# A change to a kernel

A Trainium2 kernel in Tile for eight cores. Each change is traced through the code before it is run; then its result is given, and at the end why.

## The inputs

From the reference program:

~~~python
kernel_name = 'mk_vit_tower_d1_tok_img768_r4_dad0ba'
~~~

The reference program's inputs, by name, type and shape, before any split over the cores:

~~~text
x: bfloat16 [16, 128, 192, 1]
L0_tok_dw_w: bfloat16 [192, 1, 7, 1]
L0_tok_pw_w: bfloat16 [192, 192]
L0_tok_pw_b: bfloat16 [192]
L0_tok_ln_g: bfloat16 [192]
L0_tok_ln_b: bfloat16 [192]
L0_attn_W_attn: bfloat16 [192, 576]
L0_attn_b_attn: bfloat16 [576]
L0_attn_W_proj: bfloat16 [192, 192]
L0_attn_b_proj: bfloat16 [192]
L0_ffn_Wr: bfloat16 [192, 8]
L0_ffn_w1: bfloat16 [8, 192, 768]
L0_ffn_w3: bfloat16 [8, 192, 768]
L0_ffn_w2: bfloat16 [8, 768, 192]
L0_ffn_s1: bfloat16 [192, 768]
L0_ffn_s3: bfloat16 [192, 768]
L0_ffn_s2: bfloat16 [768, 192]
~~~

## The kernel

This version passes the check below.

~~~python
import numpy as np
import ml_dtypes
import concourse.bass as bass
import concourse.tile as tile
from concourse import mybir
from contextlib import ExitStack
F32 = mybir.dt.float32
BF = mybir.dt.bfloat16
ALU = mybir.AluOpType
ACTF = mybir.ActivationFunctionType
AX = mybir.AxisListType
NE = 8
INNER = 768
D = 192
P = 128
CAP = 640
NEG = -1.0e30
SL = 120
HX = (2 * P - SL) // 2
def input_shard_spec():
    return {"x": (("core_a", "core_b", "hbm"), None, None, None)}
def _consts():
    tri = (np.arange(P)[:, None] < np.arange(P)[None, :]).astype(np.float64)
    ones = np.ones((P, P))
    mask = np.where(np.arange(P)[None, :] <= np.arange(P)[:, None], 0.0, NEG)
    iota = np.tile(np.repeat(np.arange(SL), NE)[None, :].astype(np.float64), (P, 1))
    rest = np.tile(np.arange(SL, 2 * P)[None, :].astype(np.float64), (P, 1))
    c1 = np.concatenate([mask, mask, mask, tri, ones], axis=1)
    return c1.astype(ml_dtypes.bfloat16), iota.astype(ml_dtypes.bfloat16), rest.astype(ml_dtypes.bfloat16)
def kernel(tc: tile.TileContext, ins: dict, outs: list) -> None:
    nc = tc.nc
    V, S, T, G = nc.vector, nc.scalar, nc.tensor, nc.gpsimd
    out = outs[0]
    ins = {k: v[tuple(slice(None) for _ in v.shape)] for k, v in ins.items()}
    x = ins["x"]
    c1_np, iota_np, rest_np = _consts()
    cb_d = nc.inline_tensor(c1_np, name="cbf")
    io_d = nc.inline_tensor(iota_np, name="ciota")
    rest_d = nc.inline_tensor(rest_np, name="crest")
    idb_d = nc.inline_tensor(np.eye(P).astype(ml_dtypes.bfloat16), name="cidb")
    idf_d = nc.inline_tensor(np.eye(P, dtype=np.float32), name="cidf")
    with ExitStack() as st:
        cp = st.enter_context(tc.sbuf_pool(name="const", bufs=1))
        wp = st.enter_context(tc.sbuf_pool(name="wts", bufs=1))
        ap_ = st.enter_context(tc.sbuf_pool(name="acts", bufs=1))
        wk = st.enter_context(tc.sbuf_pool(name="work", bufs=4))
        ps = st.enter_context(tc.psum_pool(name="ps", bufs=1))
        def psS(shape, dt=F32, name="pS"):
            return ps.tile(shape, dt, tag="S", bufs=4, name=name)
        def psT(shape, dt=F32, name="pT"):
            return ps.tile(shape, dt, tag="T", bufs=2, name=name)
        def psO(shape, dt=F32, name="pO"):
            return ps.tile(shape, dt, tag="O", bufs=2, name=name)
        zeros = cp.tile([P, 512], BF, name="zeros")
        V.memset(zeros[:], 0.0)
        first = cp.tile([P, 2], BF, name="first")
        S.activation(first[:], zeros[:, 0:2], ACTF.Exp)
        x_sb = cp.tile([P, 2, D], BF, name="x_sb")
        nc.sync.dma_start(out=x_sb[:], in_=x[:, :, :, 0].rearrange("b l d -> l b d"))
        identt = cp.tile([P, P], BF, name="ident")
        nc.sync.dma_start(out=identt[:], in_=idb_d[:, :])
        ident = identt[:]
        dw_sb = cp.tile([96, 2, 7], BF, name="dw_sb")
        nc.sync.dma_start(out=dw_sb[:], in_=ins["L0_tok_dw_w"].rearrange("(c p) a k b -> p c (a k b)", p=96))
        pw_sb = cp.tile([96, 2, D], BF, name="pw_sb")
        nc.sync.dma_start(out=pw_sb[:], in_=ins["L0_tok_pw_w"].rearrange("(c p) d -> p c d", p=96))
        pwT = cp.tile([97, 2, D], BF, name="pwT")
        nc.sync.dma_start(out=pwT[96:97, 1, :], in_=ins["L0_tok_pw_b"].unsqueeze(0))
        gb = cp.tile([P, 2, D], BF, name="gb")
        nc.sync.dma_start(out=gb[:, 0, :], in_=ins["L0_tok_ln_g"].partition_broadcast(P))
        nc.sync.dma_start(out=gb[:, 1, :], in_=ins["L0_tok_ln_b"].partition_broadcast(P))
        wa = cp.tile([97, 2, 3 * D], BF, name="wa")
        nc.sync.dma_start(out=wa[0:96], in_=ins["L0_attn_W_attn"].rearrange("(c p) n -> p c n", p=96))
        nc.sync.dma_start(out=wa[96:97, 1, :], in_=ins["L0_attn_b_attn"].unsqueeze(0))
        cb = cp.tile([P, 5 * P], BF, name="cb")
        nc.sync.dma_start(out=cb[:], in_=cb_d[:, :])
        mask3 = cb[:, 0:3 * P]
        tri = cb[:, 3 * P:4 * P]
        ones = cb[:, 4 * P:5 * P]
        wpj = cp.tile([97, 2, D], BF, name="wpj")
        nc.sync.dma_start(out=wpj[0:96], in_=ins["L0_attn_W_proj"].rearrange("(c p) n -> p c n", p=96))
        nc.sync.dma_start(out=wpj[96:97, 1, :], in_=ins["L0_attn_b_proj"].unsqueeze(0))
        wr = cp.tile([96, 2, NE], BF, name="wr")
        nc.sync.dma_start(out=wr[:], in_=ins["L0_ffn_Wr"].rearrange("(c p) n -> p c n", p=96))
        idf = cp.tile([P, P], F32, name="idf")
        nc.sync.dma_start(out=idf[:], in_=idf_d[:, :])
        iota = cp.tile([P, SL, NE], BF, name="iota")
        nc.sync.dma_start(out=iota[:].rearrange("p a b -> p (a b)"), in_=io_d[:, :])
        s13 = wp.tile([P, 3, INNER], BF, name="s13")
        s2 = wp.tile([P, 6, D], BF, name="s2")
        nc.sync.dma_start(out=s13[0:64], in_=ins["L0_ffn_s1"].rearrange("(c p) n -> p c n", p=64))
        nc.sync.dma_start(out=s13[64:P], in_=ins["L0_ffn_s3"].rearrange("(c p) n -> p c n", p=64))
        wts = {}
        for e in range(NE):
            a_ = wp.tile([P, 3, INNER], BF, name=f"w13_{e}")
            c_ = wp.tile([P, 6, D], BF, name=f"w2_{e}")
            nc.sync.dma_start(out=a_[0:64], in_=ins["L0_ffn_w1"][e].rearrange("(c p) n -> p c n", p=64))
            nc.sync.dma_start(out=a_[64:P], in_=ins["L0_ffn_w3"][e].rearrange("(c p) n -> p c n", p=64))
            nc.sync.dma_start(out=c_[:], in_=ins["L0_ffn_w2"][e].rearrange("(c p) n -> p c n", p=P))
            wts[e] = (a_, c_)
        nc.sync.dma_start(out=s2[:], in_=ins["L0_ffn_s2"].rearrange("(c p) n -> p c n", p=P))
        rest = cp.tile([P, 2 * HX], BF, name="rest")
        nc.sync.dma_start(out=rest[:], in_=rest_d[:, :])
        nhalf = cp.tile([P, 1], F32, name="nhalf")
        G.memset(nhalf[:], -0.5)
        limit = cp.tile([P, 3], F32, name="limit")
        G.memset(limit[:], CAP - 0.25)
        G.memset(limit[:, 1:2], 2 * CAP - 2047 - 0.5)
        ebase = cp.tile([P, 2, NE], F32, name="ebase")
        G.memset(ebase[:], float(np.e))
        xT = cp.tile([96, 2, 2, 134], BF, name="xT")
        G.memset(xT[:, :, :, 0:3], 0.0)
        G.memset(xT[:, :, :, 131:134], 0.0)
        chi = [ap_.tile([97, 2, P], BF, name=f"chi{s}") for s in range(2)]
        aT = [ap_.tile([97, 2, P], BF, name=f"aT{s}") for s in range(2)]
        oT = [ap_.tile([97, 2, P], BF, name=f"oT{s}") for s in range(2)]
        v_sb = [ap_.tile([P, 12, 17], BF, name=f"v{s}") for s in range(2)]
        wap = ap_.tile([97, 2, 24, 32], BF, name="wap")
        for s in range(2):
            G.memset(chi[s][96:97, 1, :], 1.0)
        G.memset(wap[:], 0.0)
        for s in range(2):
            G.memset(aT[s][96:97, 1, :], 1.0)
            G.memset(oT[s][96:97, 1, :], 1.0)
            G.memset(v_sb[s][:, :, 16:17], 1.0)
        w3p = ap_.tile([P, 2, 4, 32], BF, name="w3p")
        oh3 = ap_.tile([P, 2, 2, 32], BF, name="oh3")
        G.memset(w3p[:], 0.0)
        G.memset(oh3[:], 0.0)
        def warm(n):
            for _ in range(n):
                T.matmul(junkb[:], lhsT=zeros[:, 0:P], rhs=zeros[:], start=True, stop=True)
        junkb = psO([P, 512], name="junkb")
        misc = psO([P, 512], name="misc")
        po = [misc[:, 204 * s:204 * s + 204].rearrange("p (h i) -> p h i", i=17) for s in range(2)]
        pw2 = misc[0:97, 424:440].rearrange("p (s e) -> p s e", s=2)
        pws = misc[0:96, 440:448]
        pp = misc[:, 448:464].rearrange("p (s e) -> p s e", s=2)
        pct = misc[:, 464:472]
        def rstd_of(mv, eps, name):
            r = wk.tile([P, 1], F32, name=name)
            V.tensor_scalar(r[:], mv[:, 1:2], float(eps), None, op0=ALU.add)
            G.tensor_tensor(r[:], r[:], nhalf[:], op=ALU.pow)
            return r
        def stats(src, name):
            st6 = wk.tile([P, 6], F32, name="st6" + name)
            mv = wk.tile([P, 2], F32, name="mv" + name)
            V.bn_stats(st6[:], src)
            V.bn_aggr(mv[:], st6[:])
            return mv
        ms = tc.manual_schedule(engines={mybir.EngineType.PE, mybir.EngineType.DVE})
        ms.__enter__()
        diag = cp.tile([96, 14, 96], BF, name="diag")
        dwv = dw_sb[:].rearrange("p c k -> p (c k)")
        warm(7)
        for c in range(2):
            V.tensor_tensor(diag[:, 7 * c:7 * c + 7, :], ident[0:96, 0:96].unsqueeze(1).to_broadcast([96, 7, 96]),
                            dwv[:, 7 * c:7 * c + 7].unsqueeze(2).to_broadcast([96, 7, 96]), op=ALU.mult)
        pxT = []
        for s in range(2):
            p_ = psT([96, 2, P], BF, name="pxT")
            for c in range(2):
                T.transpose(p_[:, c, :], x_sb[:, s, c * 96:(c + 1) * 96], ident)
            S.copy(xT[:, :, s, 3:131], p_[:])
        ppw = psT([96, 2, D], BF, name="ppw")
        for c in range(2):
            for ec in range(2):
                T.transpose(ppw[:, c, ec * 96:(ec + 1) * 96], pw_sb[:, ec, c * 96:(c + 1) * 96], ident[0:96, 0:96])
        S.copy(pwT[0:96], ppw[:])
        clo = []
        for s in range(2):
            pc = psS([96, 2, P], name="pc")
            for c in range(2):
                for k in range(7):
                    T.matmul(pc[:, c, :], lhsT=diag[:, c * 7 + k, :], rhs=xT[:, c, s, k:k + P], start=(k == 0), stop=(k == 6))
            S.copy(chi[s][0:96], pc[:])
            l = ap_.tile([96, 2, P], BF, name=f"clo{s}")
            V.tensor_tensor(l[:], pc[:], chi[s][0:96], op=ALU.subtract)
            clo.append(l)
        py = []
        for s in range(2):
            p_ = psS([P, D], name="py")
            for c in range(2):
                kk = 96 + c
                T.matmul(p_[:], lhsT=chi[s][0:kk, c, :], rhs=pwT[0:kk, c, :], start=(c == 0), stop=False)
            for c in range(2):
                T.matmul(p_[:], lhsT=clo[s][:, c, :], rhs=pwT[0:96, c, :], start=False, stop=(c == 1))
            py.append(p_)
        for c in range(2):
            kk = 96 + c
            G.tensor_copy(wap[0:kk, c, :, 0:16], wa[0:kk, c, 0:384].rearrange("p (h i) -> p h i", i=16))
        warm(10)
        mv, rs, t1, t2, h = [0, 0], [0, 0], [0, 0], [0, 0], [0, 0]
        hT, a_sb, wpTs = [0, 0], [0, 0], []
        for s in range(2):
            mv[s] = stats(py[s][:], "a")
            rs[s] = rstd_of(mv[s], 1e-6, "rs1")
            t1[s] = wk.tile([P, D], F32, name="t1")
            V.scalar_tensor_tensor(t1[s][:], py[s][:], mv[s][:, 0:1], gb[:, 0, :], op0=ALU.subtract, op1=ALU.mult)
        for s in range(2):
            t2[s] = wk.tile([P, D], F32, name="t2")
            V.scalar_tensor_tensor(t2[s][:], t1[s][:], rs[s][:], gb[:, 1, :], op0=ALU.mult, op1=ALU.add)
            h[s] = ap_.tile([P, D], F32, name=f"h{s}")
            S.activation(h[s][:], t2[s][:], ACTF.Relu)
        for s in range(2):
            mv[s] = stats(h[s][:], "b")
            rs[s] = rstd_of(mv[s], 1e-5, "rs2")
            ph = psS([96, 2, P], F32, name="ph")
            for c in range(2):
                T.transpose(ph[:, c, :], h[s][:, c * 96:(c + 1) * 96], idf[:])
            hT[s] = ap_.tile([96, 2, P], F32, name=f"hT{s}")
            S.copy(hT[s][:], ph[:])
        for s in range(2):
            a_sb[s] = wk.tile([P, D], BF, name="a_sb")
            V.tensor_scalar(a_sb[s][:], h[s][:], mv[s][:, 0:1], rs[s][:], op0=ALU.subtract, op1=ALU.mult)
        warm(4)
        for s in range(2):
            pa = psT([96, 2, P], BF, name="paT")
            for c in range(2):
                T.transpose(pa[:, c, :], a_sb[s][:, c * 96:(c + 1) * 96], ident)
            S.copy(aT[s][0:96], pa[:])
        ms.__exit__(None, None, None)
        ms = tc.manual_schedule(engines={mybir.EngineType.PE})
        ms.__enter__()
        wapf = wap[:].rearrange("p c h i -> p c (h i)")
        qs, ks = [], []
        for s in range(2):
            tl = []
            for w in range(2):
                pq = psS([P, 3, P], name="pq")
                for g in range(3):
                    for c in range(2):
                        kk = 96 + c
                        o = (3 * w + g) * P
                        T.matmul(pq[:, g, :], lhsT=wapf[0:kk, c, o:o + P], rhs=aT[s][0:kk, c, :], start=(c == 0), stop=(c == 1))
                t_ = ap_.tile([P, 3, P], BF, name=f"qk{s}{w}")
                if w == 0:
                    S.activation(t_[:], pq[:], ACTF.Copy, scale=0.25)
                else:
                    V.tensor_copy(t_[:], pq[:])
                tl.append(t_)
            qs.append(tl[0])
            ks.append(tl[1])
            pv = psT([P, D], name="pv")
            for c in range(2):
                kk = 96 + c
                T.matmul(pv[:], lhsT=aT[s][0:kk, c, :], rhs=wa[0:kk, c, 384:576], start=(c == 0), stop=(c == 1))
            S.copy(v_sb[s][:, :, 0:16], pv[:].rearrange("p (h i) -> p h i", i=16))
        for c in range(2):
            T.matmul(pws, lhsT=ones[0:96, 0:96], rhs=wr[:, c, :], start=(c == 0), stop=(c == 1))
        wc = ap_.tile([96, 2, NE], F32, name="wc")
        wch = ap_.tile([96, 2, NE], BF, name="wch")
        wcl = ap_.tile([96, 2, NE], BF, name="wcl")
        for c in range(2):
            V.scalar_tensor_tensor(wc[:, c, :], pws, -1.0 / D, wr[:, c, :], op0=ALU.mult, op1=ALU.add)
        G.tensor_copy(wch[:], wc[:])
        G.tensor_tensor(wcl[:], wc[:], wch[:], op=ALU.subtract)
        wpT = ap_.tile([96, 2, D + 1], BF, name="wpT")
        pwp = psT([96, 2, D + 2], BF, name="pwp")
        for oc in range(2):
            T.transpose(pwp[:, oc, 0:96], wpj[0:96, 0, oc * 96:(oc + 1) * 96], ident[0:96, 0:96])
            T.transpose(pwp[:, oc, 96:193], wpj[0:97, 1, oc * 96:(oc + 1) * 96], ident[0:97, 0:97])
        S.copy(wpT[:], pwp[:, :, 0:D + 1])
        warm(2)
        def router_weights():
            for c in range(2):
                m = 96 + c
                i = 0
                for oc in range(2):
                    for w_ in (wch, wcl):
                        T.matmul(pw2[0:m, c, :], lhsT=wpT[:, oc, 96 * c:96 * c + m], rhs=w_[:, oc, :], start=(i == 0), stop=(i == 3))
                        i += 1
            w2h = ap_.tile([97, 2, NE], BF, name="w2h")
            w2l = ap_.tile([97, 2, NE], BF, name="w2l")
            for c in range(2):
                m = 96 + c
                V.tensor_copy(w2h[0:m, c, :], pw2[0:m, c, :])
                V.tensor_tensor(w2l[0:m, c, :], pw2[0:m, c, :], w2h[0:m, c, :], op=ALU.subtract)
            return w2h, w2l
        fT = ap_.tile([P, 3, 2 * P], BF, name="fT")
        f_hi = ap_.tile([P, 2, 3, 2, 64], BF, name="f_hi")
        fw = [f_hi[:, s].rearrange("p c k n -> p c (k n)") for s in range(2)]
        h2h = ap_.tile([P, 2, D], BF, name="h2h")
        h2l = ap_.tile([P, 2, D], BF, name="h2l")
        rs3 = ap_.tile([P, 2], F32, name="rs3")
        def scores(s, jp):
            scs = []
            for j in (2 * jp, 2 * jp + 1):
                sc = psS([P, 3, P], name="sc")
                T.matmul(sc[:], lhsT=ident, rhs=mask3.rearrange("p (a b) -> p a b", a=3), start=True, stop=False)
                scs.append(sc)
            for g in range(3):
                for i in range(2):
                    b = 32 * (2 * jp + i)
                    T.matmul(scs[i][:, g, :], lhsT=qs[s][b:b + 16, g, :], rhs=ks[s][b:b + 16, g, :], start=False, stop=(g == 2))
            prs = []
            for i in range(2):
                nm = wk.tile([P, 3], F32, name="nm")
                V.tensor_reduce(nm[:], scs[i][:], axis=AX.X, op=ALU.max, negate=True)
                pr = wk.tile([P, 3, P], BF, name="pr")
                for g in range(3):
                    S.activation(pr[:, g, :], scs[i][:, g, :], ACTF.Exp, bias=nm[:, g:g + 1], scale=1.0)
                prs.append(pr)
            return prs
        prTs = {}
        def transposes(s, jp, prs):
            prT = []
            for i in range(2):
                pt = psT([P, 3, P], BF, name="pt")
                for g in range(3):
                    T.transpose(pt[:, g, :], prs[i][:, g, :], ident)
                t_ = wk.tile([P, 3, P], BF, name="prT")
                V.tensor_copy(t_[:], pt[:])
                prT.append(t_)
            prTs[s, jp] = prT
        def values(s, jp):
            prT = prTs[s, jp]
            for i in range(2):
                for g in range(3):
                    hd = 4 * g + 2 * jp + i
                    T.matmul(po[s][:, hd, :], lhsT=prT[i][:, g, :], rhs=v_sb[s][:, hd, :], start=True, stop=True)
        o_sbs = [None, None]
        def normalise(s):
            rr = wk.tile([P, 12], F32, name="rr")
            V.reciprocal(rr[:], po[s][:, :, 16])
            o_sb = wk.tile([P, 12, 16], BF, name="o_sb")
            V.tensor_tensor(o_sb[:], po[s][:, :, 0:16], rr[:].unsqueeze(2).to_broadcast([P, 12, 16]), op=ALU.mult)
            o_sbs[s] = o_sb
        def o_transposed(s):
            poT = psT([96, 2, P], BF, name="poT")
            of = o_sbs[s][:].rearrange("p a b -> p (a b)")
            for c in range(2):
                T.transpose(poT[:, c, :], of[:, c * 96:(c + 1) * 96], ident)
            S.copy(oT[s][0:96], poT[:])
        def logits_h(s):
            for c in range(2):
                T.matmul(pl[:, s, :], lhsT=hT[s][:, c, :], rhs=wc[:, c, :], start=(s == 0 and c == 0), stop=False)
        def logits_o(s):
            i = 0
            for w_ in (w2h, w2l):
                for c in range(2):
                    kk = 96 + c
                    T.matmul(pl[:, s, :], lhsT=oT[s][0:kk, c, :], rhs=w_[0:kk, c, :], start=False, stop=(s == 1 and i == 3))
                    i += 1
        mv3 = [None, None]
        def project_mm(s):
            pj = psT([P, D], name="pj")
            for c in range(2):
                kk = 96 + c
                T.matmul(pj[:], lhsT=oT[s][0:kk, c, :], rhs=wpj[0:kk, c, :], start=(c == 0), stop=(c == 1))
            return pj
        def residual(s, pj):
            hh = ap_.tile([P, D], F32, name=f"h2_{s}")
            V.tensor_tensor(hh[:], h[s][:], pj[:], op=ALU.add)
            G.tensor_copy(h2h[:, s, :], hh[:])
            return hh
        def var3(s, hh):
            st6 = wk.tile([P, 6], F32, name="st6c")
            mv3[s] = wk.tile([P, 2], F32, name="mvc")
            V.bn_stats(st6[:], hh[:])
            V.bn_aggr(mv3[s][:], st6[:])
        def rstd3(s, hh):
            V.tensor_scalar(rs3[:, s:s + 1], mv3[s][:, 1:2], 1e-5, None, op0=ALU.add)
            G.tensor_tensor(rs3[:, s:s + 1], rs3[:, s:s + 1], nhalf[:], op=ALU.pow)
            G.tensor_tensor(h2l[:, s, :], hh[:], h2h[:, s, :], op=ALU.subtract)
        def norm3(s, hh):
            V.tensor_scalar(f_hi[:, s, :, 0, :], hh[:].rearrange("p (c n) -> p c n", c=3), mv3[s][:, 0:1], rs3[:, s:s + 1],
                            op0=ALU.subtract, op1=ALU.mult)
            G.tensor_copy(f_hi[:, s, :, 1, :], f_hi[:, s, :, 0, :])
        def f_transposed(s):
            sl = slice(s * P, (s + 1) * P)
            pf = psT([P, 3, P], BF, name="pf")
            for c in range(3):
                T.transpose(pf[:, c, :], fw[s][:, c, :], ident)
            S.copy(fT[:, :, sl], pf[:])
        def gate_up_chunk(pg, pu, w_, ch, rhs):
            o = slice(ch * P, (ch + 1) * P)
            for c in range(3):
                T.matmul(pg, lhsT=w_[0:64, c, o], rhs=rhs(c)[0:64], start=(c == 0), stop=(c == 2))
                T.matmul(pu, lhsT=w_[64:P, c, o], rhs=rhs(c)[64:P], start=(c == 0), stop=(c == 2))
        def gate_up_mm(w_, rhs, n, halves=(0, 1), alloc=(psS, psS)):
            tiles = []
            for hf in halves:
                pg = alloc[hf]([P, 3, n], name="pg")
                pu = alloc[hf]([P, 3, n], name="pu")
                for i in range(3):
                    gate_up_chunk(pg[:, i, :], pu[:, i, :], w_, 3 * hf + i, rhs)
                tiles.append((hf, pg, pu))
            return tiles
        def gate_up_act(tiles, dst, n):
            for hf, pg, pu in tiles:
                sg = wk.tile([P, 3, n], BF, name="sg")
                S.activation(sg[:], pg[:], ACTF.Silu)
                V.tensor_tensor(dst(hf), sg[:], pu[:], op=ALU.mult)
        b0 = scores(0, 0)
        b1 = scores(0, 1)
        w2h, w2l = router_weights()
        transposes(0, 0, b0)
        b2 = scores(1, 0)
        values(0, 0)
        transposes(0, 1, b1)
        b3 = scores(1, 1)
        values(0, 1)
        normalise(0)
        transposes(1, 0, b2)
        warm(3)
        plt = psS([P, 2, NE], name="pl")
        pl = plt[:]
        o_transposed(0)
        warm(1)
        values(1, 0)
        transposes(1, 1, b3)
        logits_h(0)
        hh0 = residual(0, project_mm(0))
        warm(2)
        values(1, 1)
        normalise(1)
        var3(0, hh0)
        rstd3(0, hh0)
        logits_h(1)
        logits_o(0)
        warm(3)
        o_transposed(1)
        norm3(0, hh0)
        warm(2)
        logits_o(1)
        ms.__exit__(None, None, None)
        ms = tc.manual_schedule(engines={mybir.EngineType.PE, mybir.EngineType.DVE})
        ms.__enter__()
        m8 = ap_.tile([P, 2, 8], F32, name="m8")
        for s in range(2):
            V.max(m8[:, s, :], pl[:, s, :])
        hh1 = residual(1, project_mm(1))
        mk = ap_.tile([P, 2, NE], BF, name="mk")
        V.tensor_tensor(mk[:], pl, m8[:, :, 1:2].to_broadcast([P, 2, NE]), op=ALU.is_ge)
        warm(2)
        T.matmul(pp, lhsT=tri, rhs=mk[:], start=True, stop=False)
        T.matmul(pp[:, 1, :], lhsT=ones, rhs=mk[:, 0, :], start=False, stop=True)
        for s in range(2):
            T.matmul(pct, lhsT=ones, rhs=mk[:, s, :], start=(s == 0), stop=(s == 1))
        var3(1, hh1)
        off = ap_.tile([P, 2, NE], F32, name="off")
        V.tensor_scalar(off[:], mk[:], -1000.0, 1000.0, op0=ALU.mult, op1=ALU.add)
        rstd3(1, hh1)
        f_transposed(0)
        warm(1)
        sact = ap_.tile([P, 6, 2 * P], BF, name="sact")
        sh0 = gate_up_mm(s13, lambda c: fT[:, c, 0:P], P, (0,))
        posm = ap_.tile([P, 2, NE], BF, name="posm")
        V.tensor_tensor(posm[:], pp, off[:], op=ALU.add)
        lg = ap_.tile([P, 2, NE], F32, name="lg")
        V.tensor_copy(lg[:], pl)
        Dh = ap_.tile([P, 2, SL, NE], BF, name="Dh")
        HS = SL // 2
        def onehot(hf, s):
            V.tensor_tensor(Dh[:, s, hf * HS:(hf + 1) * HS, :], iota[:, hf * HS:(hf + 1) * HS, :],
                            posm[:, s, :].unsqueeze(1).to_broadcast([P, HS, NE]), op=ALU.is_equal)
        h2p = ap_.tile([P, 2, D], F32, name="h2p")
        ph2 = psT([P, 2, D], name="ph2")
        for s in range(2):
            for j in range(2):
                sl = slice(64 * s, 64 * s + 64)
                T.matmul(ph2[sl, j, :], lhsT=ident[:, j::2], rhs=h2h[:, s, :], start=True, stop=False)
                T.matmul(ph2[sl, j, :], lhsT=ident[:, j::2], rhs=h2l[:, s, :], start=False, stop=True)
        S.copy(h2p[:], ph2[:])
        onehot(0, 0)
        norm3(1, hh1)
        onehot(0, 1)
        onehot(1, 0)
        onehot(1, 1)
        most = wk.tile([P, 1], F32, name="most")
        V.tensor_reduce(most[:], pct, axis=AX.X, op=ALU.max)
        V.tensor_scalar(most[:], most[:], float(SL), 4096.0, op0=ALU.is_gt, op1=ALU.mult)
        lgm = wk.tile([P, 2, NE], F32, name="lgm")
        V.tensor_tensor(lgm[:], lg[:], m8[:, :, 0:1].to_broadcast([P, 2, NE]), op=ALU.subtract)
        oh = ap_.tile([P, 2, 2, NE], F32, name="oh")
        V.tensor_tensor(oh[:, :, 0, :], lg[:], m8[:, :, 0:1].to_broadcast([P, 2, NE]), op=ALU.is_equal)
        V.tensor_tensor(lgm[:], lgm[:], rs3[:].unsqueeze(2).to_broadcast([P, 2, NE]), op=ALU.mult)
        V.tensor_tensor(oh[:, :, 1, :], lg[:], m8[:, :, 1:2].to_broadcast([P, 2, NE]), op=ALU.is_equal)
        pe = wk.tile([P, 2, NE], F32, name="pe_")
        G.tensor_tensor(pe[:], ebase[:], lgm[:], op=ALU.pow)
        for q in range(3):
            G.tensor_copy(oh3[:, :, :, 8 * q:8 * q + 8], oh[:])
        xe = ap_.tile([P, 3, NE, SL], BF, name="xe")
        gate_up_act(sh0[0:1], lambda hf: sact[:, 3 * hf:3 * hf + 3, 0:P], P)
        Dhf = Dh[:].rearrange("p s a e -> p s (a e)")
        for hf in range(2):
            for c in range(3):
                px = (psO if c == 1 else psT)([P, HS, NE], name="px")
                for s in range(2):
                    T.matmul(px[:].rearrange("p a e -> p (a e)"), lhsT=fw[s][:, c, :],
                             rhs=Dhf[:, s, hf * HS * NE:(hf + 1) * HS * NE], start=(s == 0), stop=(s == 1))
                if (hf, c) == (1, 0):
                    f_transposed(1)
                (V.tensor_copy if c == 1 else S.copy)(xe[:, c, :, hf * HS:(hf + 1) * HS], px[:].rearrange("p a e -> p e a"))
        sh0 += gate_up_mm(s13, lambda c: fT[:, c, 0:P], P, (1,))
        gate_up_act(sh0[1:2], lambda hf: sact[:, 3 * hf:3 * hf + 3, 0:P], P)
        z = wk.tile([P, 2], F32, name="z")
        V.tensor_reduce(z[:], pe[:], axis=AX.X, op=ALU.add)
        pn = wk.tile([P, 2, NE], F32, name="pn")
        V.tensor_tensor(pn[:], pe[:], mk[:], op=ALU.mult)
        dn = wk.tile([P, 2], F32, name="dn")
        V.tensor_reduce(dn[:], pn[:], axis=AX.X, op=ALU.add)
        V.scalar_tensor_tensor(dn[:], z[:], 1e-9, dn[:], op0=ALU.mult, op1=ALU.max)
        V.reciprocal(dn[:], dn[:])
        Wt = ap_.tile([P, 2, NE], F32, name="Wt")
        V.tensor_tensor(Wt[:], pn[:], dn[:].unsqueeze(2).to_broadcast([P, 2, NE]), op=ALU.mult)
        r1 = wk.tile([P, 2, NE], F32, name="r1")
        V.tensor_copy(w3p[:, :, 0, 0:8], Wt[:])
        V.tensor_tensor(r1[:], Wt[:], w3p[:, :, 0, 0:8], op=ALU.subtract)
        V.tensor_copy(w3p[:, :, 0, 8:16], r1[:])
        V.tensor_tensor(w3p[:, :, 0, 16:24], r1[:], w3p[:, :, 0, 8:16], op=ALU.subtract)
        V.tensor_copy(w3p[:, :, 1:4, 0:24], w3p[:, :, 0:1, 0:24].to_broadcast([P, 2, 3, 24]))
        ms.__exit__(None, None, None)
        st.enter_context(tc.manual_schedule(engines={mybir.EngineType.PE}))
        wtmp = ap_.tile([P, 2, 2, NE], F32, name="wtmp")
        for k in range(2):
            V.tensor_tensor(wtmp[:, :, k, :], oh[:, :, k, :], Wt[:], op=ALU.mult)
        wsel = ap_.tile([P, 2, 2], F32, name="wsel")
        V.tensor_reduce(wsel[:], wtmp[:], axis=AX.X, op=ALU.add)
        nwsel = ap_.tile([P, 1], F32, name="nwsel")
        V.tensor_scalar(nwsel[:], wsel[:, 1, 1:2], -1.0, None, op0=ALU.mult)
        pfirst = psO([P, NE], name="pfirst")
        for s in range(2):
            T.matmul(pfirst[:], lhsT=ones, rhs=oh3[:, s, 0, 0:NE], start=(s == 0), stop=(s == 1))
        V.tensor_scalar(w3p[:, 0, 0, 24:32], pfirst[:], most[:], None, op0=ALU.add)
        gate_up_act(gate_up_mm(s13, lambda c: fT[:, c, P:2 * P], P, alloc=(psO, psT)), lambda hf: sact[:, 3 * hf:3 * hf + 3, P:2 * P], P)
        def exchange():
            pw3 = psO([P, 2, P], BF, name="pw3")
            for s in range(2):
                T.transpose(pw3[:, s, :], w3p[:, s].rearrange("p k e -> p (k e)"), ident)
            wmine = ap_.tile([P, 2 * P], BF, name="wmine")
            V.tensor_copy(wmine[:], pw3[:].rearrange("p s t -> p (s t)"))
            wall = ap_.tile([P, 8, 2 * P], BF, name="wall")
            with tc.collective(replica_groups=[list(range(8))], shared_outs=[wall[:]], sems=1) as cc:
                (recv,) = cc.sems
                inc = cc.remote_dma_broadcast_einops(wall[:], wmine[:], remote_sem=recv, repeat="R p f -> S p R f")
                cc.wait_inc(recv, inc, acquire=[wall[:]])
            poh = psO([P, P], BF, name="poh")
            for s in range(2):
                T.transpose(poh[64 * s:64 * s + 64, :], oh3[:, s].rearrange("p k e -> p (k e)"), ident)
            ohT = ap_.tile([P, P], BF, name="ohT")
            V.tensor_copy(ohT[:], poh[:])
            return wall, ohT
        cnt = ap_.tile([P, 2, 4], F32, name="cnt")
        def rank_piece(q, k):
            wallf = wall[:].rearrange("p r t -> p (r t)")
            pk = [psO([P, 512], name=f"prank{s}") for s in range(2)]
            for s in range(2):
                b = 64 * s + 32 * k
                T.matmul(pk[s][:], lhsT=ohT[b:b + 24, :], rhs=wallf[b:b + 24, q * 512:(q + 1) * 512], start=True, stop=True)
            return pk
        def greater(q, pk, s, k):
            junk = wk.tile([P, 512], BF, name="junk")
            V.tensor_scalar(junk[:], pk[s][:], wsel[:, s, k:k + 1], None, op0=ALU.is_gt, op1=ALU.add, accum_out=cnt[:, s, q:q + 1])
        def rank_use(q, pk):
            greater(q, pk, 0, 1)
            junk2 = wk.tile([P, 512], BF, name="junk2")
            S.activation(junk2[:], pk[1][:], ACTF.Sign, bias=nwsel[:], scale=1.0, accum_out=cnt[:, 1, q:q + 1])
        def any_left():
            tot = wk.tile([P, 1], F32, name="tot")
            V.tensor_reduce(tot[:], wall[:, :, 0], axis=AX.X, op=ALU.add)
            pany = psT([1, NE], name="pany")
            T.matmul(pany[:], lhsT=tot[:], rhs=idf[:, 24:32], start=True, stop=True)
            left = ap_.tile([1, 1], mybir.dt.int32, name="left")
            V.tensor_reduce(left[:], pany[:], axis=AX.X, op=ALU.max)
            return left
        C = ap_.tile([SL, NE, 2 * P], BF, name="C")
        Dw = ap_.tile([P, 2, NE, SL], BF, name="Dw")
        Wb = ap_.tile([P, 2, NE], BF, name="Wb")
        def below(lim, name):
            rank = wk.tile([P, 2], F32, name="rank")
            V.tensor_reduce(rank[:], cnt[:], axis=AX.X, op=ALU.add)
            keep = ap_.tile([P, 2], F32, name=name)
            V.tensor_tensor(keep[:], rank[:], lim, op=ALU.is_lt)
            return keep
        def weigh(first_choice, keep1):
            for s in range(2):
                V.scalar_tensor_tensor(Wb[:, s, :], wtmp[:, s, 1, :], keep1[:, s:s + 1], first_choice[:, s, :], op0=ALU.mult, op1=ALU.add)
            for s in range(2):
                V.tensor_tensor(Dw[:, s], Dh[:, s].rearrange("p a e -> p e a"), Wb[:, s, :].unsqueeze(2).to_broadcast([P, NE, SL]), op=ALU.mult)
        def build_C(s):
            for hf in range(2):
                pC = (psO if s == 0 else psT)([SL, 4, P], BF, name="pC")
                for e4 in range(4):
                    T.transpose(pC[:, e4, :], Dw[:, s, 4 * hf + e4, :], ident)
                (S.copy if hf == 0 else V.tensor_copy)(C[:, 4 * hf:4 * hf + 4, s * P:(s + 1) * P], pC[:])
        eo = ap_.tile([SL, NE, D], BF, name="eo")
        acts = {}
        def first(p, g):
            if g == 0:
                acts[p] = wk.tile([P, 12, SL], BF, name="act")
            pg = psS([P, 4, SL], name="pg")
            pu = psS([P, 4, SL], name="pu")
            for i in range(4):
                k, ch = divmod(4 * g + i, 6)
                gate_up_chunk(pg[:, i, :], pu[:, i, :], wts[2 * p + k][0], ch, lambda c: xe[:, c, 2 * p + k, :])
            sg = wk.tile([P, 4, SL], BF, name="sg")
            S.activation(sg[:], pg[:], ACTF.Silu)
            V.tensor_tensor(acts[p][:, 4 * g:4 * g + 4, :], sg[:], pu[:], op=ALU.mult)
        def second(e):
            p, k = divmod(e, 2)
            peo = psT([SL, D], name="peo")
            for ic in range(6):
                T.matmul(peo[:], lhsT=acts[p][:, 6 * k + ic, :], rhs=wts[e][1][:, ic, :], start=(ic == 0), stop=(ic == 5))
            S.copy(eo[:, e, :], peo[:])
        first(0, 0)
        first(0, 1)
        first(0, 2)
        wall, ohT = exchange()
        first(1, 0)
        second(0)
        second(1)
        first(1, 1)
        pk = rank_piece(0, 1)
        first(1, 2)
        rank_use(0, pk)
        second(2)
        pk = rank_piece(1, 1)
        first(2, 0)
        rank_use(1, pk)
        second(3)
        pk = rank_piece(2, 1)
        first(2, 1)
        rank_use(2, pk)
        first(2, 2)
        pk = rank_piece(3, 1)
        second(4)
        rank_use(3, pk)
        first(3, 0)
        keep1 = below(limit[:, 0:2], "keep1")
        weigh(wtmp[:, :, 0, :], keep1)
        second(5)
        left = any_left()
        first(3, 1)
        build_C(0)
        first(3, 2)
        build_C(1)
        def overflow(e):
            n = 2 * HX
            D2 = wk.tile([P, 2, n], BF, name="D2")
            V.tensor_tensor(D2[:], rest[:].unsqueeze(1).to_broadcast([P, 2, n]), posm[:, :, e:e + 1].to_broadcast([P, 2, n]), op=ALU.is_equal)
            xe2 = wk.tile([P, 3, n], BF, name="xe2")
            px2 = psS([P, 3, n], name="px2")
            for c in range(3):
                for s in range(2):
                    T.matmul(px2[:, c, :], lhsT=fw[s][:, c, :], rhs=D2[:, s, :], start=(s == 0), stop=(s == 1))
            S.copy(xe2[:], px2[:])
            a2 = wk.tile([P, 6, n], BF, name="a2")
            w_, w2_ = wts[e]
            for hf in range(2):
                gate_up_act(gate_up_mm(w_, lambda c: xe2[:, c, :], n, (hf,)), lambda h_: a2[:, 3 * h_:3 * h_ + 3, :], n)
            D2w = wk.tile([P, 2, n], BF, name="D2w")
            V.tensor_tensor(D2w[:], D2[:], Wb[:, :, e:e + 1].to_broadcast([P, 2, n]), op=ALU.mult)
            eo2 = wk.tile([HX, 2, D], BF, name="eo2")
            C2 = wk.tile([HX, 2, 2 * P], BF, name="C2")
            for k in range(2):
                ks_ = slice(k * HX, (k + 1) * HX)
                pe2 = psT([HX, D], name="pe2")
                for ic in range(6):
                    T.matmul(pe2[:], lhsT=a2[:, ic, ks_], rhs=w2_[:, ic, :], start=(ic == 0), stop=(ic == 5))
                S.copy(eo2[:, k, :], pe2[:])
                pc2 = psT([HX, 2, P], BF, name="pc2")
                for s in range(2):
                    T.transpose(pc2[:, s, :], D2w[:, s, ks_], ident)
                V.tensor_copy(C2[:, k, :], pc2[:].rearrange("p s t -> p (s t)"))
            po2 = psS([P, 2, D], name="po2")
            for j in range(2):
                for k in range(2):
                    T.matmul(po2[:, j, :], lhsT=C2[:, k, j::2], rhs=eo2[:, k, :], start=(k == 0), stop=(k == 1))
            V.tensor_tensor(h2p[:], h2p[:], po2[:], op=ALU.add)
        def shared_out():
            pO = [psO([P, D], name="pO") for _ in range(2)]
            for j in range(2):
                for ic in range(6):
                    T.matmul(pO[j][:], lhsT=sact[:, ic, j::2], rhs=s2[:, ic, :], start=(ic == 0), stop=False)
            return pO
        def combine(pO, e, j):
            T.matmul(pO[j][:], lhsT=C[:, e, j::2], rhs=eo[:, e, :], start=False, stop=(e == NE - 1))
        def finish(pO):
            o_out = ap_.tile([P, 2, D], BF, name="o_out")
            for j in range(2):
                combine(pO, NE - 1, j)
                last = V.tensor_tensor(o_out[:, j, :], pO[j][:], h2p[:, j, :], op=ALU.add)
            every = ap_.tile([P, 8, 2 * D], BF, name="every")
            with tc.collective(replica_groups=[list(range(8))], shared_outs=[every[:]], sems=1) as cc:
                (recv,) = cc.sems
                inc = cc.remote_dma_broadcast_einops(every[:], o_out[:].rearrange("p s d -> p (s d)"), remote_sem=recv,
                                                     repeat="R p f -> S p R f")
                cc.wait_inc(recv, inc, acquire=[every[:]])
            nc.sync.dma_start(out=out[:, :, :].flatten().rearrange("(r p f) -> p r f", r=8, p=P), in_=every[:])
            return last
        pO = shared_out()
        second(6)
        for e in range(NE - 4):
            for j in range(2):
                combine(pO, e, j)
        second(7)
        for e in range(NE - 4, NE - 1):
            for j in range(2):
                combine(pO, e, j)
        last = finish(pO)
        with tc.issue_after(last.ins):
            rleft = nc.values_load(left[0:1, 0:1], min_val=0, max_val=8 * (4096 + 2 * P))
        with tc.If(rleft > CAP):
            for q in range(4):
                pk = rank_piece(q, 0)
                for s in range(2):
                    greater(q, pk, s, 0)
            keep0 = below(limit[:, 0:1].to_broadcast([P, 2]), "keep0")
            w0 = wk.tile([P, 2, NE], F32, name="w0")
            for s in range(2):
                V.tensor_scalar(w0[:, s, :], wtmp[:, s, 0, :], keep0[:, s:s + 1], None, op0=ALU.mult)
            weigh(w0, keep1)
            for s in range(2):
                build_C(s)
            for e in range(NE):
                overflow(e)
            pO = shared_out()
            for e in range(NE - 1):
                for j in range(2):
                    combine(pO, e, j)
            finish(pO)
~~~

## The check

Each version is built for the chip and then run in the instruction-level simulator with its race detector on. The run must end, and the outputs must be finite and agree with the reference within bounds. A version can fail by a data race, a semaphore race, a deadlock, NaN or inf, wrong values, a read of memory that it has not written, or a refusal by the build. The simulator fills memory that was never written with NaN and refuses most reads of bytes that still belong to an earlier tile. Tile gives a tile its slot at its first write; tiles of one tag take their slots in the order in which the code first writes them, while other ready work may be reordered; a deadlock over slots is found when the kernel is built.

## Change 1, to the kernel above

~~~diff
--- before.py
+++ after.py
@@ -106,6 +106,8 @@
         limit = cp.tile([P, 3], F32, name="limit")
         G.memset(limit[:], CAP - 0.25)
         G.memset(limit[:, 1:2], 2 * CAP - 2047 - 0.5)
+        minus1 = cp.tile([P, 2], F32, name="minus1")
+        G.memset(minus1[:], -1.0)
         ebase = cp.tile([P, 2, NE], F32, name="ebase")
         G.memset(ebase[:], float(np.e))
         xT = cp.tile([96, 2, 2, 134], BF, name="xT")
@@ -278,8 +280,8 @@
                 V.tensor_tensor(w2l[0:m, c, :], pw2[0:m, c, :], w2h[0:m, c, :], op=ALU.subtract)
             return w2h, w2l
         fT = ap_.tile([P, 3, 2 * P], BF, name="fT")
-        f_hi = ap_.tile([P, 2, 3, 2, 64], BF, name="f_hi")
-        fw = [f_hi[:, s].rearrange("p c k n -> p c (k n)") for s in range(2)]
+        f_hi = ap_.tile([P, 2, 5 * 64], BF, name="f_hi")
+        fw = [[f_hi[:, s, o:o + P] for o in (0, 64, 192)] for s in range(2)]
         h2h = ap_.tile([P, 2, D], BF, name="h2h")
         h2l = ap_.tile([P, 2, D], BF, name="h2l")
         rs3 = ap_.tile([P, 2], F32, name="rs3")
@@ -364,20 +366,21 @@
             G.tensor_tensor(rs3[:, s:s + 1], rs3[:, s:s + 1], nhalf[:], op=ALU.pow)
             G.tensor_tensor(h2l[:, s, :], hh[:], h2h[:, s, :], op=ALU.subtract)
         def norm3(s, hh):
-            V.tensor_scalar(f_hi[:, s, :, 0, :], hh[:].rearrange("p (c n) -> p c n", c=3), mv3[s][:, 0:1], rs3[:, s:s + 1],
-                            op0=ALU.subtract, op1=ALU.mult)
-            G.tensor_copy(f_hi[:, s, :, 1, :], f_hi[:, s, :, 0, :])
+            V.tensor_scalar(f_hi[:, s, 0:128], hh[:, 0:128], mv3[s][:, 0:1], rs3[:, s:s + 1], op0=ALU.subtract, op1=ALU.mult)
+            V.tensor_scalar(f_hi[:, s, 192:320].rearrange("p (k n) -> p k n", k=2), hh[:, 128:192].unsqueeze(1).to_broadcast([P, 2, 64]),
+                            mv3[s][:, 0:1], rs3[:, s:s + 1], op0=ALU.subtract, op1=ALU.mult)
+            G.tensor_copy(f_hi[:, s, 128:192], f_hi[:, s, 0:64])
         def f_transposed(s):
             sl = slice(s * P, (s + 1) * P)
             pf = psT([P, 3, P], BF, name="pf")
             for c in range(3):
-                T.transpose(pf[:, c, :], fw[s][:, c, :], ident)
+                T.transpose(pf[:, c, :], fw[s][c], ident)
             S.copy(fT[:, :, sl], pf[:])
         def gate_up_chunk(pg, pu, w_, ch, rhs):
             o = slice(ch * P, (ch + 1) * P)
             for c in range(3):
                 T.matmul(pg, lhsT=w_[0:64, c, o], rhs=rhs(c)[0:64], start=(c == 0), stop=(c == 2))
-                T.matmul(pu, lhsT=w_[64:P, c, o], rhs=rhs(c)[64:P], start=(c == 0), stop=(c == 2))
+                T.matmul(pu, lhsT=w_[64:P, (1, 0, 2)[c], o], rhs=rhs(c)[64:P], start=(c == 0), stop=(c == 2))
         def gate_up_mm(w_, rhs, n, halves=(0, 1), alloc=(psS, psS)):
             tiles = []
             for hf in halves:
@@ -477,45 +480,52 @@
         V.tensor_tensor(oh[:, :, 0, :], lg[:], m8[:, :, 0:1].to_broadcast([P, 2, NE]), op=ALU.is_equal)
         V.tensor_tensor(lgm[:], lgm[:], rs3[:].unsqueeze(2).to_broadcast([P, 2, NE]), op=ALU.mult)
         V.tensor_tensor(oh[:, :, 1, :], lg[:], m8[:, :, 1:2].to_broadcast([P, 2, NE]), op=ALU.is_equal)
-        pe = wk.tile([P, 2, NE], F32, name="pe_")
-        G.tensor_tensor(pe[:], ebase[:], lgm[:], op=ALU.pow)
+        pe = wk.tile([P, 2, 2, NE], F32, name="pe_")
+        G.tensor_tensor(pe[:, :, 0, :], ebase[:], lgm[:], op=ALU.pow)
         for q in range(3):
             G.tensor_copy(oh3[:, :, :, 8 * q:8 * q + 8], oh[:])
         xe = ap_.tile([P, 3, NE, SL], BF, name="xe")
         gate_up_act(sh0[0:1], lambda hf: sact[:, 3 * hf:3 * hf + 3, 0:P], P)
         Dhf = Dh[:].rearrange("p s a e -> p s (a e)")
         for hf in range(2):
-            for c in range(3):
-                px = (psO if c == 1 else psT)([P, HS, NE], name="px")
+            xs = slice(hf * HS, (hf + 1) * HS)
+            for c in (0, 2):
+                px = (psT if c == 0 else psO)([P, HS, NE], name="px")
                 for s in range(2):
-                    T.matmul(px[:].rearrange("p a e -> p (a e)"), lhsT=fw[s][:, c, :],
+                    T.matmul(px[:].rearrange("p a e -> p (a e)"), lhsT=fw[s][c],
                              rhs=Dhf[:, s, hf * HS * NE:(hf + 1) * HS * NE], start=(s == 0), stop=(s == 1))
-                if (hf, c) == (1, 0):
+                if (hf, c) == (1, 2):
                     f_transposed(1)
-                (V.tensor_copy if c == 1 else S.copy)(xe[:, c, :, hf * HS:(hf + 1) * HS], px[:].rearrange("p a e -> p e a"))
+                pxe = px[:].rearrange("p a e -> p e a")
+                if c == 0:
+                    S.copy(xe[:, 0, :, xs], pxe)
+                    V.tensor_copy(xe[64:P, 1, :, xs], pxe[0:64])
+                    S.copy(xe[0:64, 1, :, xs], pxe[64:P])
+                else:
+                    V.tensor_copy(xe[:, 2, :, xs], pxe)
         sh0 += gate_up_mm(s13, lambda c: fT[:, c, 0:P], P, (1,))
         gate_up_act(sh0[1:2], lambda hf: sact[:, 3 * hf:3 * hf + 3, 0:P], P)
-        z = wk.tile([P, 2], F32, name="z")
-        V.tensor_reduce(z[:], pe[:], axis=AX.X, op=ALU.add)
-        pn = wk.tile([P, 2, NE], F32, name="pn")
-        V.tensor_tensor(pn[:], pe[:], mk[:], op=ALU.mult)
-        dn = wk.tile([P, 2], F32, name="dn")
-        V.tensor_reduce(dn[:], pn[:], axis=AX.X, op=ALU.add)
-        V.scalar_tensor_tensor(dn[:], z[:], 1e-9, dn[:], op0=ALU.mult, op1=ALU.max)
-        V.reciprocal(dn[:], dn[:])
-        Wt = ap_.tile([P, 2, NE], F32, name="Wt")
-        V.tensor_tensor(Wt[:], pn[:], dn[:].unsqueeze(2).to_broadcast([P, 2, NE]), op=ALU.mult)
-        r1 = wk.tile([P, 2, NE], F32, name="r1")
-        V.tensor_copy(w3p[:, :, 0, 0:8], Wt[:])
-        V.tensor_tensor(r1[:], Wt[:], w3p[:, :, 0, 0:8], op=ALU.subtract)
-        V.tensor_copy(w3p[:, :, 0, 8:16], r1[:])
-        V.tensor_tensor(w3p[:, :, 0, 16:24], r1[:], w3p[:, :, 0, 8:16], op=ALU.subtract)
-        V.tensor_copy(w3p[:, :, 1:4, 0:24], w3p[:, :, 0:1, 0:24].to_broadcast([P, 2, 3, 24]))
         ms.__exit__(None, None, None)
         st.enter_context(tc.manual_schedule(engines={mybir.EngineType.PE}))
+        G.tensor_tensor(pe[:, :, 1, :], pe[:, :, 0, :], mk[:], op=ALU.mult)
+        zd = wk.tile([P, 2, 2, 7], F32, name="zd")
+        G.tensor_tensor(zd[:, :, :, 0:4], pe[:, :, :, 0:4], pe[:, :, :, 4:8], op=ALU.add)
+        G.tensor_tensor(zd[:, :, :, 4:6], zd[:, :, :, 0:2], zd[:, :, :, 2:4], op=ALU.add)
+        G.tensor_tensor(zd[:, :, :, 6:7], zd[:, :, :, 4:5], zd[:, :, :, 5:6], op=ALU.add)
+        dn = wk.tile([P, 2], F32, name="dn")
+        G.tensor_scalar(dn[:], zd[:, :, 0, 6], 1e-9, None, op0=ALU.mult)
+        G.tensor_tensor(dn[:], dn[:], zd[:, :, 1, 6], op=ALU.max)
+        G.tensor_tensor(dn[:], dn[:], minus1[:], op=ALU.pow)
+        Wt = ap_.tile([P, 2, NE], F32, name="Wt")
+        G.tensor_tensor(Wt[:], pe[:, :, 1, :], dn[:].unsqueeze(2).to_broadcast([P, 2, NE]), op=ALU.mult)
+        r1 = wk.tile([P, 2, NE], F32, name="r1")
+        G.tensor_copy(w3p[:, :, 0, 0:8], Wt[:])
+        G.tensor_tensor(r1[:], Wt[:], w3p[:, :, 0, 0:8], op=ALU.subtract)
+        G.tensor_copy(w3p[:, :, 0, 8:16], r1[:])
+        G.tensor_tensor(w3p[:, :, 0, 16:24], r1[:], w3p[:, :, 0, 8:16], op=ALU.subtract)
+        G.tensor_copy(w3p[:, :, 1:4, 0:24], w3p[:, :, 0:1, 0:24].to_broadcast([P, 2, 3, 24]))
         wtmp = ap_.tile([P, 2, 2, NE], F32, name="wtmp")
-        for k in range(2):
-            V.tensor_tensor(wtmp[:, :, k, :], oh[:, :, k, :], Wt[:], op=ALU.mult)
+        G.tensor_tensor(wtmp[:], oh[:], Wt[:].unsqueeze(2).to_broadcast([P, 2, 2, NE]), op=ALU.mult)
         wsel = ap_.tile([P, 2, 2], F32, name="wsel")
         V.tensor_reduce(wsel[:], wtmp[:], axis=AX.X, op=ALU.add)
         nwsel = ap_.tile([P, 1], F32, name="nwsel")
@@ -644,7 +654,7 @@
             px2 = psS([P, 3, n], name="px2")
             for c in range(3):
                 for s in range(2):
-                    T.matmul(px2[:, c, :], lhsT=fw[s][:, c, :], rhs=D2[:, s, :], start=(s == 0), stop=(s == 1))
+                    T.matmul(px2[:, c, :], lhsT=fw[s][c], rhs=D2[:, s, :], start=(s == 0), stop=(s == 1))
             S.copy(xe2[:], px2[:])
             a2 = wk.tile([P, 6, n], BF, name="a2")
             w_, w2_ = wts[e]
~~~

### Trace

1. The hunks in order.
 - New `minus1` [P,2] F32 in `const`, filled by G.memset.
 - `f_hi` goes from [P,2,3,2,64] to [P,2,320]; `fw[s]` becomes three windows at columns 0, 64 and 192.
 - `norm3` becomes two V.tensor_scalar writes and one G copy. `f_transposed` uses `fw[s][c]`. `gate_up_chunk` permutes the w3 chunk index by (1,0,2).
 - `pe` grows to [P,2,2,NE]. The px loop runs c in (0,2), tags T and O, and `xe[:, 1]` is filled by two half copies that change partitions. `f_transposed(1)` moves to (1,2).
 - The softmax tail moves from V, inside the PE+DVE schedule, to G after it. `z` and `pn` go, `zd` [P,2,2,7] comes, and `wtmp` becomes one G op.
 - `overflow` uses `fw[s][c]`.

2. Feature layout. `f_hi[:, s, 0:128]` takes `hh[:, 0:128]`, so chunk 0 sits at 0:64 and chunk 1 at 64:128. The G copy puts chunk 0 at 128:192. The broadcast write puts chunk 2 at 192:256 and 256:320. All 320 columns are written. Window 0 is (chunk 0, chunk 1), window 64 is (1,0), window 192 is (2,2). The last window ends at 192+128=320, in bounds.

3. Do gate and up contract matching chunks? Gate uses `w_[0:64, c, o]` with `rhs(c)[0:64]`: the lower halves hold chunks 0, 1, 2. Up uses `w_[64:P, (1, 0, 2)[c], o]` with the upper halves, which hold 1, 0, 2. Both sums cover each chunk once, in the same pairing. The start and stop flags still follow c, so `pg` and `pu` open and close as before. After the transposes `fT[:, c]` has this layout, which serves the shared expert.

4. Does `xe` have the same layout? The matmul with `lhsT=fw[s][0]` gives px rows 0:64 = chunk 0 and rows 64:128 = chunk 1; `xe[:, 0]` takes it whole. `xe[64:P, 1]` takes `pxe[0:64]` (chunk 0) and `xe[0:64, 1]` takes `pxe[64:P]` (chunk 1), which is (1,0) as window 64 requires. `xe[:, 2]` comes from `fw[s][2]`. hf=0 writes slots 0:60, hf=1 60:120; every byte of the three planes has a writer. `overflow` computes all three c directly from the windows into px2, consistent with `gate_up_chunk`.

5. Are the half copies legal? V reads PSUM partitions 0 to 63 and writes SBUF 64 to 127; S does the reverse. Starts are 0 and 64, 64 partitions each, and neither wraps past 127. The Trainium skill's VectorE page tracks the starting quadrants of inputs and of outputs separately, per memory, and its consequence is only that an instruction is held. Its hang needs two SBUF tensor inputs in different quadrants; these copies have one PSUM input. No hang arises.

6. Bank collision: for c=0 both S and V read one px bank, and the Trainium skill's PSUM page counts read against read on one bank and quadrant as a collision. The order is `S.copy(xe[:, 0...])`, `V.tensor_copy(xe[64:P, 1...])`, `S.copy(xe[0:64, 1...])`. All three go through the same px tile, and Tile serializes two engines on one bank of one tensor. This closes; the manual schedule fixes issue order and drops no dependency.

7. Slots, tag T (2 bufs): pf(0), ph2, px(0,0), px(1,0), pf(1), then later tiles. px(0,0) takes pf(0)'s slot, freed by `S.copy(fT...)`. px(1,0) takes ph2's, freed by `S.copy(h2p...)`. pf(1) waits for the three copies of px(0,0). The V copy among them follows `gate_up_act(sh0[0:1]...)` in DVE order, which needs only PE work already issued. No DVE instruction ahead of it needs pf(1) or anything after it on PE.

8. Slots, tag O (2 bufs): junkb and misc hold both. junkb's last use is `warm(1)` after `f_transposed(0)`. misc's last read is `V.tensor_reduce(most[:], pct...)`, before the loop in DVE order. px(0,2) and px(1,2) then enter, two tiles as the old c=1 pair was. Next pfirst needs px(0,2)'s V copy. The next pg needs px(1,2)'s copy, and pu needs `V.tensor_scalar(w3p[:, 0, 0, 24:32], pfirst[:], ...)`. That write depends on pfirst and `most`; if tracked against G's writes to `w3p`, those depend on `pe` and `mk`, never on a later PE instruction. No cycle.

9. `f_transposed(1)` reads `fw[1][1]`, which includes the G copy of columns 128:192. That copy is in `norm3(1)`, ahead in the code, and G waits on nothing from the px loop for it.

10. G chain, values. `pe[:, :, 0]` is e to the lgm, `pe[:, :, 1]` is that times `mk`. `zd` 0:4 adds columns 0:4 and 4:8; 4:6 adds 0:2 and 2:4; 6 adds 4 and 5. Entry 6 is the full sum of 8. Index 0 along dim 2 is z, index 1 is the masked sum, so `dn = max(1e-9*z, masked)` as before. All seven entries are written before reading.

11. Can `dn` raised to `minus1` give inf? The top expert has lgm=0 and mask 1, giving 1, and the masked sum has normally two terms of at most 1. `dn` lies near 1 to 2, so the power is finite and is the old reciprocal up to rounding. `minus1` [P,2] matches `dn`. pow with a tensor exponent on G already runs with `nhalf`.

12. Operands on G: no PSUM appears, since `pe`, `mk`, `zd`, `dn`, `Wt`, `w3p`, `oh` and `wtmp` are all SBUF. Longest patterns have three free dims, such as `Wt` broadcast to [P,2,2,NE] with steps 8, 0, 1. The skill's scalar-operand page names three 3-D patterns for the tensor-tensor form, and its SBUF page keeps the partition count outside the pairs, so three free dims fit. `G.tensor_scalar` with one immediate is a new form here; the Trainium skill does not list it under common operations, nor exclude it.

13. Does the three-way split stay exact on G? `w3p` 0:8 is Wt in bf16, `r1` the remainder, 8:16 its bf16, 16:24 the last remainder. Three 8-bit significands cover fp32's 24 bits. `wsel` adds one nonzero product to zeros, so a token's own rank comparison still ties. `w3p` keeps 24:32 for V's counter; the copies to slots 1:4 come after the split in the code.

14. Dependencies across the move: `wsel` and `Wb` read `wtmp`, now from G; the tile accesses carry the wait. Consecutive G instructions work on the same partitions, so the cross-core hazard of the GPSIMD page does not arise. Removed `z` and `pn` have no other reader. Space changes by a few hundred bytes.

15. Weighing: no fault found. The riskiest new access is the partition-shifted fill of `xe[:, 1]`; `(1, 0, 2)[c]` together with the serialized copies closes it. What remains is a builder refusal of a G form or a small shift in rounding. The forecast is a pass.

Verdict before the run: it passes the check (chance of passing: 87 in 100).

### Result

The version was refused by the build.

~~~text
AssertionError: tensor_tensor on nc.gpsimd: max with in0 dt.float32, in1 dt.float32 and out dt.float32 has no Pool-engine datapath: with a floating-point out the Pool engine runs only pow, or add, subtract and mult on floating-point inputs (neuron-cc: NCC_IBIR766 "the Pool engine only supports pow/add/subtract/mult for float TensorTensor", or NCC_IXCG966 / NCC_IXCG083 when in0 is a 32- or 64-bit integer); use nc.vector.tensor_tensor
~~~

## Trying a fix

The message refuses a `max` by tensor_tensor on nc.gpsimd with fp32 inputs and output: for a floating-point output the Pool engine runs only pow, add, subtract and mult. The only such line is `G.tensor_tensor(dn[:], dn[:], zd[:, :, 1, 6], op=ALU.max)`, which change 1 brought in when it moved the softmax tail; before, V did this max inside `V.scalar_tensor_tensor`. The other new G tensor_tensor lines use add, mult, subtract or pow on F32 or BF operands, so none repeats the slip. A repair can supply the same lower bound of 1e-9 times z on an engine whose tensor_tensor has max. Both operands are in SBUF, so V can take this one instruction, while the sums, the power, the weights and the split stay on G. An add in place of the max would change the formula.

~~~diff
--- before.py
+++ after.py
@@ -515,5 +515,5 @@
         dn = wk.tile([P, 2], F32, name="dn")
         G.tensor_scalar(dn[:], zd[:, :, 0, 6], 1e-9, None, op0=ALU.mult)
-        G.tensor_tensor(dn[:], dn[:], zd[:, :, 1, 6], op=ALU.max)
+        V.tensor_tensor(dn[:], dn[:], zd[:, :, 1, 6], op=ALU.max)
         G.tensor_tensor(dn[:], dn[:], minus1[:], op=ALU.pow)
         Wt = ap_.tile([P, 2, NE], F32, name="Wt")
~~~

The refused pair of engine and operation is gone, and V already runs max. Tile adds the waits from G to V and back. The V instruction needs only `pe` and `mk` through G, no later PE work, so it adds no cycle over the slots; space and values stay as traced. What remains is a fault that the refusal hid, such as a later G form or a refusal of the shifted `xe` copies. That weighs little, since the build had traced past those copies. Chance of passing: 85 in 100.

The patched version passed the check.

The run confirms that `max` on V is accepted and that the remaining G forms, `G.tensor_scalar` included, build and give values within bounds; the patched version was not run on a chip. The patch cures the fault for the check. It gives up one instruction of the move and adds a hop from G to V and back, which the data need. Taking `dn` back to V together with its reciprocal would also serve, but would undo more.

## Why change 1 failed

The deciding rule comes from the builder: a Pool tensor_tensor with a floating-point output has only four operators, and max is not one of them. It is applied as each instruction is created, before any scheduling. Until the change these lines were safe because the softmax tail took its maximum on the Vector engine, which has that operator.

On a chip. The build refuses this version, so no program exists and nothing reaches a chip.

The trace in hindsight. Step 12 went wrong. It checked the G operands for memory and pattern rank, then asked about legality only for `G.tensor_scalar`; no step tested the operator of the max line. Step 10 had read `dn = max(1e-9*z, masked)` as arithmetic alone, and step 11 checked only pow.

The printed code gave a hint: the kernel before the change uses `G.tensor_tensor` only with pow and subtract, so max, like add and mult, was a Pool operator with no precedent there. The list of legal operators is not printed before the run; it had to be known. Step 15 did leave a "builder refusal of a G form" as residual risk, without naming the form.

Step 14 says consecutive G instructions work on the same partitions. That holds for the tail, where every operand starts at partition 0. The doubt about `G.tensor_scalar` is settled for the check: its line stands unchanged in the patched version, which passed.

To carry over. When float work moves from the Vector engine to Pool, list the operator of every moved tensor_tensor and compare it with pow, add, subtract and mult; a tensor_tensor max with a floating-point output has no Pool datapath and can stay on the Vector engine.
